# A change to a kernel

A Trainium2 kernel in Tile for eight cores. Each change is traced through the code before it is run; then its result is given, and at the end why.

## The inputs

From the reference program:

~~~python
kernel_name = 'mk_xattn_ffn_d2_seqx_r4_cc5652'
~~~

The reference program's inputs, by name, type and shape, before any split over the cores:

~~~text
x: bfloat16 [8, 512, 256]
ctx_1024: bfloat16 [8, 64, 256]
mask_Bx1x1xS2_ff0: bfloat16 [8, 1, 1, 64]
L0_xattn_wq: bfloat16 [256, 256]
L0_xattn_bq: bfloat16 [256]
L0_xattn_wk: bfloat16 [256, 256]
L0_xattn_bk: bfloat16 [256]
L0_xattn_wv: bfloat16 [256, 256]
L0_xattn_bv: bfloat16 [256]
L0_xattn_wo: bfloat16 [256, 256]
L0_xattn_bo: bfloat16 [256]
L0_ffn_w_router: bfloat16 [256]
L0_ffn_w_block: bfloat16 [256, 256]
L1_xattn_Wq: bfloat16 [256, 256]
L1_xattn_bq: bfloat16 [256]
L1_xattn_Wk: bfloat16 [256, 256]
L1_xattn_bk: bfloat16 [256]
L1_xattn_Wv: bfloat16 [256, 256]
L1_xattn_bv: bfloat16 [256]
L1_xattn_Wo: bfloat16 [256, 256]
L1_xattn_bo: bfloat16 [256]
L1_ffn_gate_w: bfloat16 [8, 256]
L1_ffn_gate_up_proj: bfloat16 [8, 2048, 256]
L1_ffn_down_proj: bfloat16 [8, 256, 1024]
~~~

## The kernel

This version passes the check below. Parts that the changes do not touch are left out, as marked.

~~~python
import contextlib
import numpy as np
import ml_dtypes
import concourse.bass as bass
from concourse import mybir
from concourse.dve_ops import TENSOR_TENSOR_REDUCE
from concourse.libnrt import CoreAddress, logical_to_physical_core_id
from concourse.replica_groups import get_dma_mask_from_physical
A = mybir.AluOpType
F = mybir.ActivationFunctionType
AX = mybir.AxisListType
f32 = mybir.dt.float32
f16 = mybir.dt.float16
bf16 = mybir.dt.bfloat16
GROUPS = [list(range(8))]
C8 = ("core_a", "core_b", "hbm")
def input_shard_spec():
    return {
        "x": (C8, None, None),
        "ctx_1024": (C8, None, None),
        "mask_Bx1x1xS2_ff0": (C8, None, None, None),
        "L1_ffn_gate_up_proj": (C8, None, None),
        "L1_ffn_down_proj": (C8, None, None),
    }
def _consts():
    p = np.arange(128)[:, None]
    c = np.arange(128)[None, :]
    ident = (p == c).astype(np.float32)
    kmask = 0.25 * (p // 16 == np.arange(8)[None, :])
    m2 = ((p >= 64) == (np.arange(32)[None, :] >= 16)).astype(np.float32)
    ind = np.zeros((128, 8, 128), np.float32)
    for j in range(8):
        ind[:, j, :] = -1.0 * ((p < 96) & (p % 32 == 1 + 2 * j + (c >= 64)))
    ones = np.ones((128, 128), np.float32)
    tri = (p < c).astype(np.float32)
    return np.concatenate([ident, kmask, m2, ind.reshape(128, -1), ones, tri], 1).astype(ml_dtypes.bfloat16)
def kernel(tc, ins, outs):
    nc = tc.nc
    out = outs[0]
    cst = nc.inline_tensor(_consts(), name="cst_tab")
    iot = nc.inline_tensor(np.arange(1, 1025, dtype=np.float16)[None, :], name="iota_tab")
    NCST = cst.shape[1]
    with tc.tile_pool(name="wp", bufs=1) as wp, tc.tile_pool(name="sp", bufs=1) as sp, \
            tc.tile_pool(name="tp", bufs=2) as tp, contextlib.ExitStack() as front:
        ps = front.enter_context(tc.tile_pool(name="ps", bufs=2, space=bass.MemoryType.PSUM))
        order = {}
        def seq(i):
            e = i.ins.engine
            if e in order:
                tc.add_manual_dep(i.ins, order[e].ins.name, mybir.DependencyInfo(mybir.DependencyClass.NoSync, mybir.DependencyReason.DATA))
            order[e] = i
            return i
        class InOrder:
            def __init__(self, eng):
                self.eng = eng
            def __getattr__(self, name):
                f = getattr(self.eng, name)
                return lambda *a, **k: seq(f(*a, **k))
        V, S, T, G = InOrder(nc.vector), InOrder(nc.scalar), InOrder(nc.tensor), InOrder(nc.gpsimd)
        def psS(dt=f32, n=1024):
            return ps.tile([128, n], dt, name="psS", tag="S", bufs=2)
        def psA(dt=f32, n=512):
            return ps.tile([128, n], dt, name="psA", tag="a", bufs=3)
        def psW(dt=f32, n=512):
            return ps.tile([128, n], dt, name="psW", tag="w", bufs=1)
        S.preload_act_table_set("natural_log_exp_and_others")
        wz = sp.tile([128, 512], bf16, name="wz", tag="jk2")
        V.memset(wz[:], 0.0)
        wzp = psW()
        for _ in range(7):
            T.matmul(wzp[:], lhsT=wz[:, 0:128], rhs=wz[:], start=True, stop=True)
        xb = sp.tile([128, 4, 256], bf16, name="xb", tag="xh", bufs=3)
        xsrc = ins["x"].rearrange("b (p j) d -> p (b j) d", p=128)
        nc.sync.dma_start(out=xb[:, 0:2], in_=xsrc[:, 0:2])
        nc.sync.dma_start(out=xb[:, 2:4], in_=xsrc[:, 2:4])
        ck = sp.tile([128, 168], bf16, name="ck")
        nc.scalar.dma_start(out=ck[:], in_=cst[:, 0:168])
        cx = sp.tile([64, 256], bf16, name="cx")
        nc.sync.dma_start(out=cx[:], in_=ins["ctx_1024"].rearrange("b k d -> (b k) d"))
        wraw = [sp.tile([128, 4, 2, 256], bf16, name="wraw0", tag="wr0"), sp.tile([128, 6, 2, 256], bf16, name="wraw1", tag="wr1")]
        wtr = sp.tile([128, 4, 2, 256], bf16, name="wtr", tag="wtr")
        slots = {"L0_xattn_wk": (0, 0), "L0_xattn_wq": (0, 1), "L0_xattn_wv": (0, 2), "L0_xattn_wo": (0, 3), "L0_ffn_w_block": (1, 4),
                 "L1_xattn_Wk": (1, 0), "L1_xattn_Wq": (1, 1), "L1_xattn_Wv": (1, 2), "L1_xattn_Wo": (1, 3)}
        def load_w(name, eng):
            a, b = slots[name]
            t = wraw[a][:, b]
            eng.dma_start(out=t, in_=ins[name].rearrange("(a p) d -> p a d", p=128))
            return t
        def load_col(name, eng):
            t = wp.tile([128, 2], bf16, name="c_" + name)
            eng.dma_start(out=t[:], in_=ins[name].rearrange("(a p) -> p a", p=128))
            return t
        def load_row(name, eng):
            t = wp.tile([128, 256], bf16, name="r_" + name)
            eng.dma_start(out=t[:], in_=ins[name][:].unsqueeze(0).to_broadcast([128, 256]))
            return t
        def load_row1(name, eng):
            t = wp.tile([1, 256], bf16, name="r_" + name)
            eng.dma_start(out=t[:], in_=ins[name][:].unsqueeze(0))
            return t
        wk0 = load_w("L0_xattn_wk", nc.scalar)
        wq0 = load_w("L0_xattn_wq", nc.scalar)
        bk0 = load_col("L0_xattn_bk", nc.sync)
        bq0 = load_col("L0_xattn_bq", nc.sync)
        gur = sp.tile([128, 16, 256], bf16, name="gur", tag="pT", bufs=2)
        gsrc = ins["L1_ffn_gate_up_proj"].rearrange("e (a p) d -> p (e a) d", p=128)
        nc.sync.dma_start(out=gur[:, 0:8], in_=gsrc[:, 0:8])
        nc.sync.dma_start(out=gur[:, 8:16], in_=gsrc[:, 8:16])
        wv0 = load_w("L0_xattn_wv", nc.sync)
        wo0 = load_w("L0_xattn_wo", nc.sync)
        ck2 = sp.tile([128, NCST - 168], bf16, name="ck2")
        nc.sync.dma_start(out=ck2[:], in_=cst[:, 168:NCST])
        mk = sp.tile([128, 64], bf16, name="mk")
        nc.sync.dma_start(out=mk[:], in_=ins["mask_Bx1x1xS2_ff0"].rearrange("b o q k -> (b o q) k").to_broadcast([128, 64]))
        bv0 = load_row1("L0_xattn_bv", nc.sync)
        bo0 = load_row1("L0_xattn_bo", nc.sync)
        wr = load_row("L0_ffn_w_router", nc.sync)
        wk1 = load_w("L1_xattn_Wk", nc.sync)
        bk1 = load_row1("L1_xattn_bk", nc.sync)
        wb = load_w("L0_ffn_w_block", nc.sync)
        wq1 = load_w("L1_xattn_Wq", nc.sync)
        bq1 = load_col("L1_xattn_bq", nc.sync)
        gw = sp.tile([8, 256], bf16, name="gw")
        nc.sync.dma_start(out=gw[:], in_=ins["L1_ffn_gate_w"][:, :])
        wo1 = load_w("L1_xattn_Wo", nc.sync)
        bo1 = load_row("L1_xattn_bo", nc.sync)
        wv1 = load_w("L1_xattn_Wv", nc.sync)
        bv1 = load_row1("L1_xattn_bv", nc.sync)
        x1 = sp.tile([128, 4, 256], f32, name="x1", tag="xf", bufs=5)
        dnr = sp.tile([128, 2, 1024], bf16, name="dnr", tag="xf", bufs=5)
        nc.sync.dma_start(out=dnr[:], in_=ins["L1_ffn_down_proj"].rearrange("e (a p) d -> p (e a) d", p=128))
        iota = sp.tile([128, 1024], f16, name="iota")
        nc.sync.dma_start(out=iota[:], in_=iot[:, :].to_broadcast([128, 1024]))
        identb = ck[:, 0:128]
        kmask = ck[:, 128:136]
        m2 = ck[:, 136:168]
        ind = ck2[:, 0:1024].rearrange("p (j c) -> p j c", j=8)
        ones = ck2[:, 1024:1152]
        tri = ck2[:, 1152:1280]
        eps = sp.tile([128, 1], f32, name="eps")
        V.memset(eps[:], 1e-5)
        msb = []
        for L in range(2):
            msb.append([])
            for h in range(2):
                t = sp.tile([128, 2, 128], bf16, name="ms%d%d" % (L, h))
                G.memset(t[:], 0.0)
                if L:
                    G.memset(t[:, :, 0:65:32], 1.0)
                msb[-1].append(t)
        ident16 = sp.tile([128, 128], f16, name="ident16")
        ident32 = sp.tile([128, 128], f32, name="ident32")
        m2f = sp.tile([128, 2], f32, name="m2f")
        G.tensor_copy(ident16[:], identb)
        G.tensor_copy(m2f[:], m2[:, 0:32:16])
        def cols_f32(b, name):
            t = sp.tile([128, 2], f32, name=name)
            G.tensor_copy(t[:], b[:])
            return t
        def evac(eng, dst, src):
            if eng is S:
                S.copy(dst, src)
            else:
                eng.tensor_copy(dst, src)
        def transpose_w(w, o, eng, pt):
            for k in range(2):
                for a in range(2):
                    T.transpose(pt[:, k * 256 + a * 128:k * 256 + (a + 1) * 128], w[:, a, k * 128:(k + 1) * 128], identb)
            if eng is not None:
                evac(eng, o.rearrange("p a d -> p (a d)"), pt[:])
        def k_mm(wkT, pk):
            for hh in range(2):
                for k in range(2):
                    T.matmul(pk[:, hh * 64:hh * 64 + 64], lhsT=wkT[:, k, hh * 128:(hh + 1) * 128], rhs=cT[:, k, 0, :], start=(k == 0), stop=(k == 1))
        def spread(kbd, hh, kt, eng):
            eng.tensor_tensor(kbd[:, hh], kt.unsqueeze(1).to_broadcast([128, 8, 64]), kmask.unsqueeze(2).to_broadcast([128, 8, 64]), op=A.mult)
        def prep_v(wvT, bv, pv):
            for k in range(2):
                T.matmul(pv[:, 0:256], lhsT=cT[:, k].rearrange("p r c -> p (r c)"), rhs=wvT[:, k, :], start=(k == 0), stop=False)
            T.matmul(pv[:, 0:256], lhsT=ones[0:1, :], rhs=bv[:], start=False, stop=True)
            return pv
        def place_v(L, pv, eng):
            vbd = wp.tile([128, 8, 34], f16, name="vbd%d" % L)
            G.tensor_copy(vbd[:, :, 32:34], m2[:, 0:32:16].unsqueeze(1).to_broadcast([128, 8, 2]))
            for i in range(2):
                o, src = vbd[:, :, i * 16:(i + 1) * 16], pv[:, 0:256].rearrange("p (j c) -> p j c", j=8)[:, :, i * 16:(i + 1) * 16]
                if eng is S:
                    S.activation(o, src, F.Copy, scale=m2f[:, i:i + 1])
                else:
                    eng.tensor_scalar(o, src, m2f[:, i:i + 1], None, A.mult)
            return vbd
        def stats(x, h, mv, o=0):
            sts = []
            for j in (2 * h - o, 2 * h + 1 - o):
                sts.append(tp.tile([128, 6], f32, name="st", bufs=4))
                V.bn_stats(sts[-1][:], x[:, j, :])
            for i in range(2):
                V.bn_aggr(mv[:, 2 * h + i, :], sts[i][:])
        def psO():
            return psS(f32, 512)[:].rearrange("p (j d) -> p j d", j=2)
        def rstd(mv, rs, a, b):
            S.activation(rs[:, a:b], mv[:, a:b, 1], F.Ln, bias=eps[:])
            S.activation(rs[:, a:b], rs[:, a:b], F.Exp, scale=-0.5)
        def nbias(mv, rs, nb, a, b):
            V.scalar_tensor_tensor(nb[:, a:b], mv[:, a:b, 0], -1.0, rs[:, a:b], A.mult, A.mult)
        def ln_tiles(name):
            return (sp.tile([128, 4, 2], f32, name="mv" + name), sp.tile([128, 4], f32, name="rs" + name),
                    sp.tile([128, 4], f32, name="nb" + name))
        def apply(o, x, rs, nb, j, eng, o_=0):
            src = x[:, j - o_, :]
            if eng is S:
                S.activation(o[:, j, :], src, F.Identity, bias=nb[:, j:j + 1], scale=rs[:, j:j + 1])
            else:
                eng.tensor_scalar(o[:, j, :], src, rs[:, j:j + 1], nb[:, j:j + 1], A.mult, A.add)
        def to_T(xn, o, h, eng):
            pt = psA(f16, 512)
            for k in range(2):
                for i in range(2):
                    T.transpose(pt[:, k * 256 + i * 128:k * 256 + (i + 1) * 128], xn[:, 2 * h + i, k * 128:(k + 1) * 128], ident16[:])
            evac(eng, o[:, :, h * 256:(h + 1) * 256], pt[:].rearrange("p (k c) -> p k c", k=2))
        def q_half(wqT, xT, qT, bqf, h, eng=V):
            pq = (psW() if h else psA(), psA())
            for hh in range(2):
                for k in range(2):
                    T.matmul(pq[hh][:, 0:256], lhsT=wqT[:, k, hh * 128:(hh + 1) * 128], rhs=xT[:, k, h * 256:(h + 1) * 256], start=(k == 0), stop=(k == 1))
            S.activation(qT[:, 0, h * 256:(h + 1) * 256], pq[0][:, 0:256], F.Identity, bias=bqf[:, 0:1])
            if eng is S:
                S.activation(qT[:, 1, h * 256:(h + 1) * 256], pq[1][:, 0:256], F.Identity, bias=bqf[:, 1:2])
            else:
                V.tensor_scalar(qT[:, 1, h * 256:(h + 1) * 256], pq[1][:, 0:256], bqf[:, 1:2], None, A.add)
        def mask_mm(mrow):
            sc = psS()
            for hh in range(2):
                T.matmul(sc[:, hh * 512:(hh + 1) * 512], lhsT=ones, rhs=mrow, start=True, stop=False)
            return sc
        def score_mm(sc, qT, kbd, j, start):
            for hh in range(2):
                T.matmul(sc[:, hh * 512:(hh + 1) * 512], lhsT=qT[:, hh, j * 128:(j + 1) * 128], rhs=kbd[:, hh].rearrange("p h k -> p (h k)"), start=start, stop=True)
        def scores(qT, kbd, mrow, j):
            sc = psS() if mrow is None else mask_mm(mrow)
            score_mm(sc, qT, kbd, j, mrow is None)
            return sc
        def rowmax(o, sc):
            V.tensor_reduce(o, sc[:].rearrange("p (h k) -> p h k", h=16), axis=AX.X, op=A.max)
        def warm(n):
            pt = psW()
            for _ in range(n):
                T.matmul(pt[:], lhsT=ones, rhs=ck2[:, 0:512], start=True, stop=True)
        def max_T(ms, mT, h, eng):
            pm = psA(bf16, 512)
            for i in range(2):
                T.transpose(pm[:, i * 128:(i + 1) * 128], ms[:, i, :], identb)
            evac(eng, mT[:, h * 256:(h + 1) * 256], pm[:, 0:256])
        def exps(kbd, qT, indL, mT, pT, h, hh):
            sT = psS()
            for i in range(4):
                o = sT[:, i * 256:(i + 1) * 256]
                T.matmul(o, lhsT=kbd[:, hh, 2 * i:2 * i + 2, :].rearrange("p h k -> p (h k)"), rhs=qT[:, hh, h * 256:(h + 1) * 256], start=True, stop=False)
                T.matmul(o, lhsT=indL[:, hh * 4 + i, :], rhs=mT[:, h * 256:(h + 1) * 256], start=False, stop=True)
            S.activation(pT[:, hh * 4:hh * 4 + 4, :].rearrange("p a c -> p (a c)"), sT[:], F.Exp)
        def pv_mm(pT, vbd, i):
            pc = psA()
            for jp in range(8):
                T.matmul(pc[:, jp * 34:(jp + 1) * 34], lhsT=pT[:, jp, i * 128:(i + 1) * 128], rhs=vbd[:, jp, :], start=True, stop=True)
            return pc[:, 0:272].rearrange("p (j c) -> p j c", j=8)
        def normalise(pcs, cn, h):
            rds = []
            for i in range(2):
                rds.append(tp.tile([128, 8, 2], f32, name="rdn"))
                V.reciprocal(rds[i][:], pcs[i][:, :, 32:34])
            for i in range(2):
                V.tensor_tensor(cn[:, 2 * h + i, :].rearrange("p (j s c) -> p j s c", j=8, s=2), pcs[i][:, :, 0:32].rearrange("p j (s c) -> p j s c", s=2), rds[i][:].unsqueeze(3).to_broadcast([128, 8, 2, 16]), op=A.mult)
        def o_mm(cT_, woT, po, h):
            for i in range(2):
                for hh in range(2):
                    T.matmul(po[:, i, :], lhsT=cT_[:, hh, (2 * h + i) * 128:(2 * h + i + 1) * 128], rhs=woT[:, hh, :], start=False, stop=(i + hh == 2))
        mine = sp.tile([128, 4096], bf16, name="mine", tag="pT", bufs=2)
        mind = sp.tile([128, 2048], bf16, name="mind", tag="xf", bufs=5)
        every = sp.tile([128, 8, 4096], bf16, name="every", tag="every", bufs=1)
        everd = sp.tile([128, 8, 2048], bf16, name="everd")
        def expert_T(n, pt, eng):
            if n < 4:
                for k in range(2):
# ... lines 284 to 298 left out
        cc = moe.enter_context(tc.collective(replica_groups=GROUPS, shared_outs=[every[:], everd[:]], sems=3))
        def send(n, dst, src):
            inc = cc.remote_dma_broadcast_einops(dst, src, remote_sem=cc.sems[n], repeat="R p f -> S p R f")
            seq(cc.triggers[-1])
            return inc
        xn0 = sp.tile([128, 4, 256], f16, name="xn0", tag="xh", bufs=3)
        xT0 = sp.tile([128, 2, 512], f16, name="xT0", tag="xT", bufs=2)
# ... lines 306 to 310 left out
        pt = psA(bf16, 512)
        for k in range(2):
            T.transpose(pt[:, k * 128:k * 128 + 64], cx[:, k * 128:(k + 1) * 128], identb[0:64, 0:64])
        cT = sp.tile([128, 2, 2, 64], bf16, name="cT")
# ... lines 315 to 326 left out
        kbd0 = wp.tile([128, 2, 8, 64], f16, name="kbd0")
        kts = [sp.tile([128, 64], f32, name="kt%d" % i) for i in range(2)]
# ... lines 329 to 335 left out
        qT0 = sp.tile([128, 2, 512], f16, name="qT0", tag="qT", bufs=1)
# ... lines 337 to 342 left out
        mf = sp.tile([128, 64], f32, name="mf")
        mh = sp.tile([128, 3, 64], bf16, name="mh")
        mr = sp.tile([128, 64], bf16, name="mr")
        ind1 = sp.tile([128, 8, 128], bf16, name="ind1")
# ... lines 347 to 359 left out
        mT0 = sp.tile([128, 512], bf16, name="mT0", tag="mT")
# ... lines 361 to 368 left out
        pT0 = [sp.tile([128, 8, 256], f16, name="pT0%d" % h, tag="pTh", bufs=2) for h in range(2)]
# ... lines 370 to 373 left out
        gst = sp.tile([8, 6], f32, name="gst")
        gmv = sp.tile([8, 2], f32, name="gmv")
        V.bn_stats(gst[:], gw[:])
        wst = sp.tile([128, 6], f32, name="wst")
        wmv = sp.tile([128, 2], f32, name="wmv")
# ... lines 379 to 381 left out
        gwc = sp.tile([8, 256], f32, name="gwc")
        wrc = sp.tile([128, 256], f32, name="wrc")
# ... lines 384 to 388 left out
        gwT = sp.tile([128, 2, 16], f16, name="gwT")
        wgT = sp.tile([128, 2, 16], f16, name="wgT")
        gtmp = sp.tile([128, 2, 16], f32, name="gtmp")
        gt2 = sp.tile([128, 2, 16], f32, name="gt2")
        wo1T = wraw[1][:, 5]
        def gate_prep1():
            pg = psW()
            for k in range(2):
                T.transpose(pg[:, k * 8:k * 8 + 8], gwc[:, k * 128:(k + 1) * 128], ident32[0:8, 0:8])
            S.copy(gtmp[:, :, 0:8], pg[:, 0:16].rearrange("p (k c) -> p k c", k=2))
            G.tensor_copy(gwT[:, :, 0:8], gtmp[:, :, 0:8])
            G.tensor_tensor(gwT[:, :, 8:16], gtmp[:, :, 0:8], gwT[:, :, 0:8], op=A.subtract)
        def gate_prep2(eng):
            pg = psW()
            for f in range(2):
                for k in range(2):
                    T.matmul(pg[:, f * 16:(f + 1) * 16], lhsT=wo1T[:, k, f * 128:(f + 1) * 128], rhs=gwT[:, k, :], start=(k == 0), stop=(k == 1))
            evac(eng, gt2[:], pg[:, 0:32].rearrange("p (k c) -> p k c", k=2))
            G.tensor_tensor(gt2[:, :, 0:8], gt2[:, :, 0:8], gt2[:, :, 8:16], op=A.add)
            G.tensor_copy(wgT[:, :, 0:8], gt2[:, :, 0:8])
            G.tensor_tensor(wgT[:, :, 8:16], gt2[:, :, 0:8], wgT[:, :, 0:8], op=A.subtract)
        cn0 = sp.tile([128, 4, 256], f16, name="cn0", tag="xh", bufs=3)
        cTx0 = sp.tile([128, 2, 512], f16, name="cTx0", tag="cTx", bufs=1)
        def residual0(po, h):
            T.matmul(po[:], lhsT=ones[0:1, :], rhs=bo0[:].unsqueeze(1).to_broadcast([1, 2, 256]), start=True, stop=False)
            for i in range(2):
                T.matmul(po[:, i, :], lhsT=identb, rhs=xb[:, 2 * h + i, :], start=False, stop=False)
        def router(j):
            jk = tp.tile([128, 256], bf16, name="jk", bufs=2)
            V.scalar_tensor_tensor(jk[:], x1[:, j, :], 1.0, wrc[:], A.mult, A.mult, accum_out=raw[:, j:j + 1])
        raw = sp.tile([128, 4], f32, name="raw")
        scr = sp.tile([128, 4], f32, name="scr")
        mv1, rs1, nb1 = ln_tiles("f")
        kbd1 = wp.tile([128, 2, 8, 64], f16, name="kbd1")
# ... lines 423 to 437 left out
        kt1 = sp.tile([128, 2, 64], f32, name="kt1")
# ... lines 439 to 451 left out
        xn1h = sp.tile([128, 4, 256], f16, name="xn1h", tag="xh", bufs=3)
        xT1 = sp.tile([128, 2, 512], f16, name="xT1", tag="xT", bufs=2)
        v1 = sp.tile([128, 4, 256], f32, name="v1", tag="xf", bufs=5)
        ges = [sp.tile([128, 2, 256], f32, name="ge%d" % h, tag="ge%d" % h) for h in range(2)]
# ... lines 456 to 463 left out
        def spread_scores(h):
            for j in (2 * h, 2 * h + 1):
                T.transpose(pb[:, j * 128:(j + 1) * 128], scr[:, j:j + 1].to_broadcast([128, 128]), ident32[:])
        def block(h):
            ph = psS(f32, 512)
            for i in range(2):
                j = h * 2 + i
                for k in range(2):
                    T.matmul(ph[:, i * 256:(i + 1) * 256], lhsT=xT1[:, k, j * 128:(j + 1) * 128], rhs=wb[:, k, :], start=(k == 0), stop=(k == 1))
            return ph
        def v1_add(j):
            G.tensor_tensor(v1[:, j, :], x1[:, j, :], xn1h[:, j, :], op=A.add)
        def ge_sub(j):
            G.tensor_tensor(ges[j // 2][:, j % 2, :], ges[j // 2][:, j % 2, :], xn1h[:, j, :], op=A.subtract)
# ... lines 478 to 504 left out
        rank = sp.tile([128, 4], f32, name="rank")
        sel = sp.tile([128, 4], f32, name="sel")
        def ranks(h, between=lambda: None):
            for j in (2 * h, 2 * h + 1):
                if j % 2:
                    between()
                jk2 = sp.tile([128, 512], bf16, name="jk2%d" % j, tag="jk2" if j % 2 else "jk3")
                V.tensor_scalar(jk2[:], pb[:], scr[:, j:j + 1], 0.0, A.is_gt, A.add, accum_out=rank[:, j:j + 1])
            V.tensor_scalar(sel[:, 2 * h:2 * h + 2], rank[:, 2 * h:2 * h + 2], 383.5, None, A.is_lt)
        ranks(0)
        warm(2)
        x2 = sp.tile([128, 4, 256], f32, name="x2", tag="xf", bufs=5)
        mv2, rs2, nb2 = ln_tiles("a1")
        def merge(j):
            V.scalar_tensor_tensor(x2[:, j, :], ges[j // 2][:, j % 2, :], sel[:, j:j + 1], v1[:, j, :], A.mult, A.add)
# ... lines 520 to 522 left out
        xr1 = sp.tile([128, 4, 256], f32, name="xr1", tag="xf", bufs=5)
        x3 = sp.tile([128, 4, 256], f32, name="x3", tag="xf", bufs=5)
        xn2 = sp.tile([128, 4, 256], f16, name="xn2", tag="xh", bufs=3)
        xT2 = sp.tile([128, 2, 512], f16, name="xT2", tag="xT", bufs=2)
        hl = sp.tile([128, 2, 4, 256], f16, name="hl", tag="pT", bufs=2)
        mrow = mr[:].unsqueeze(1).to_broadcast([128, 8, 64])
        def split_residual(j):
            G.tensor_tensor(xr1[:, j, :], x2[:, j, :], bo1[:], op=A.add)
            G.tensor_copy(hl[:, 0, j, :], xr1[:, j, :])
            G.tensor_tensor(hl[:, 1, j, :], xr1[:, j, :], hl[:, 0, j, :], op=A.subtract)
# ... lines 533 to 545 left out
        qT1 = sp.tile([128, 2, 512], f16, name="qT1", tag="qT", bufs=1)
# ... lines 547 to 560 left out
        mx = [sp.tile([128, 2, 16], f32, name="mx%d" % h) for h in range(2)]
        r1 = [sp.tile([128, 2, 16], f32, name="r1%d" % h) for h in range(2)]
        def split_max(h):
            ms = msb[1][h]
            G.tensor_copy(ms[:, :, 1:17], mx[h][:])
            G.tensor_tensor(r1[h][:], mx[h][:], ms[:, :, 1:17], op=A.subtract)
            G.tensor_copy(ms[:, :, 33:49], r1[h][:])
            G.tensor_tensor(ms[:, :, 65:81], r1[h][:], ms[:, :, 33:49], op=A.subtract)
        for j in range(4):
            split_residual(j)
# ... lines 571 to 573 left out
        xhl = [sp.tile([128, 2, 2, 256], f16, name="xhl%d" % h, tag="ge%d" % h) for h in range(2)]
        def residual_T(h, part, eng, pt):
            for k in range(2):
                for i in range(2):
                    T.transpose(pt[:, k * 256 + i * 128:k * 256 + (i + 1) * 128], hl[:, part, 2 * h + i, k * 128:(k + 1) * 128], ident16[:])
            evac(eng, xhl[h][:, part].rearrange("p k c -> p (k c)"), pt[:])
        mT1 = sp.tile([128, 512], bf16, name="mT1", tag="mT")
        sc.append(scores(qT1, kbd1, mrow, 2))
        rowmax(mx[1][:, 0, :], sc[2])
        residual_T(0, 0, S, psW(f16, 512))
        sc.append(scores(qT1, kbd1, mrow, 3))
        inc2 = send(2, everd[:], mind[:])
        max_T(msb[1][0], mT1, 0, S)
# ... lines 587 to 589 left out
        pT1 = [sp.tile([128, 8, 256], f16, name="pT1%d" % h, tag="pTh", bufs=2) for h in range(2)]
# ... lines 591 to 600 left out
        def residual1(h):
            po.append(psO())
            for part in range(2):
                T.matmul(po[h][:], lhsT=ident16[:], rhs=hl[:, part, 2 * h:2 * h + 2, :], start=(part == 0), stop=False)
        residual1(0)
        cn1 = sp.tile([128, 4, 256], f16, name="cn1", tag="xh", bufs=3)
        cTx1 = sp.tile([128, 2, 512], f16, name="cTx1", tag="cTx", bufs=1)
        lg = sp.tile([128, 4, 8], f32, name="lg")
        top = sp.tile([128, 4, 8], f32, name="top")
        def gate(h):
            pl = psW()
            for i in range(2):
                j = 2 * h + i
                mm = [(xhl[h][:, part, k, i * 128:(i + 1) * 128], gwT[:, k, :]) for part in range(2) for k in range(2)]
                mm += [(cTx1[:, hh, j * 128:(j + 1) * 128], wgT[:, hh, :]) for hh in range(2)]
                for n, (l, r) in enumerate(mm):
                    T.matmul(pl[:, i * 16:(i + 1) * 16], lhsT=l, rhs=r, start=(n == 0), stop=(n == len(mm) - 1))
            V.tensor_reduce(lg[:, 2 * h:2 * h + 2, :], pl[:, 0:32].rearrange("p (a s e) -> p a e s", a=2, s=2), axis=AX.X, op=A.add)
            for j in (2 * h, 2 * h + 1):
                V.max(top[:, j, :], lg[:, j, :])
        normalise(pcs, cn1, 0)
        pcs = [pv_mm(pT1[1], vbd1, 0), pv_mm(pT1[1], vbd1, 1)]
# ... lines 623 to 627 left out
        o_mm(cTx1, wo1, po[0], 0)
        S.copy(x3[:, 0:2, :], po[0][:])
        mv3, rs3, nb3 = ln_tiles("g")
        gate(1)
        sl = sp.tile([128, 4, 8], f32, name="sl")
        slb = sp.tile([128, 4, 8], bf16, name="slb")
        e1 = sp.tile([128, 4, 8], f32, name="e1")
        V.tensor_tensor(slb[:], lg[:], top[:, :, 1:2].to_broadcast([128, 4, 8]), op=A.is_ge)
        stats(x3, 0, mv3)
        pr = psA()
        o_mm(cTx1, wo1, po[1], 1)
        for j in range(4):
            T.matmul(pr[:, 32:40], lhsT=ones, rhs=slb[:, j, :], start=(j == 0), stop=(j == 3))
        T.matmul(pr[:, 0:32], lhsT=tri, rhs=slb[:].rearrange("p j e -> p (j e)"), start=True, stop=False)
        for j in range(3):
            T.matmul(pr[:, 8 * (j + 1):32], lhsT=ones, rhs=slb[:, j:j + 1, :].to_broadcast([128, 3 - j, 8]), start=False, stop=(j == 2))
        warm(11)
        S.copy(x3[:, 2:4, :], po[1][:])
        rstd(mv3, rs3, 0, 2)
        V.tensor_tensor(sl[:], lg[:], top[:, :, 1:2].to_broadcast([128, 4, 8]), op=A.is_ge)
        ni = sp.tile([1, 8], mybir.dt.int32, name="ni")
        V.tensor_scalar(ni[:], pr[0:1, 32:40], 1.0, None, A.max)
        rl = sp.tile([128, 4, 8], f32, name="rl")
        V.scalar_tensor_tensor(rl[:], pr[:, 0:32].rearrange("p (j e) -> p j e", j=4), 1.0, sl[:], A.add, A.mult)
        nbias(mv3, rs3, nb3, 0, 2)
        xn3h = sp.tile([128, 4, 256], bf16, name="xn3h", tag="xh", bufs=3)
        apply(xn3h, x3, rs3, nb3, 0, S)
        apply(xn3h, x3, rs3, nb3, 1, S)
        stats(x3, 1, mv3)
        rstd(mv3, rs3, 2, 4)
        ET = mybir.EngineType
        def counts(engines):
            _, cnt = nc.values_load_multi_w_load_instructions(ni[0:1, 0:8], engines=engines, min_val=1, max_val=512, skip_runtime_bounds_check_because='counts are clamped when they are written')
            return cnt
        def shapes(eng_, cnt):
            lst = []
            for q in range(2):
                rr = [eng_.shape_register(q * 4 + i) for i in range(4)]
                eng_.move_shape(rr, [[(1, cnt[q * 4 + i])] for i in range(4)])
                lst += rr
            return lst
        sV = shapes(nc.vector, counts([ET.DVE]))
        P = [sp.tile([128, 4, 512], bf16, name="P%d" % i, tag="pTh", bufs=2) for i in range(2)]
        def onehot(e, tiles=range(4)):
            for j in tiles:
                seq(nc.vector.tensor_scalar(P[e % 2][:, j, :].shape_from_register(sV[e]), iota[:, 0:512].shape_from_register(sV[e]), rl[:, j, e:e + 1], None, A.is_equal))
        onehot(0, (0, 1))
        nbias(mv3, rs3, nb3, 2, 4)
        onehot(0, (2, 3))
        apply(xn3h, x3, rs3, nb3, 2, S)
        apply(xn3h, x3, rs3, nb3, 3, V)
        S.preload_act_table_set("silu_and_others")
        cn8 = sp.tile([128, 8], f32, name="cn8")
        V.tensor_copy(cn8[:], pr[:, 32:40])
        dd = sp.tile([128, 4], f32, name="dd")
        cnt = counts([ET.PE, ET.Activation])
        sT, s1 = shapes(nc.tensor, cnt), shapes(nc.scalar, cnt)
        w1 = sp.tile([128, 4], f32, name="w1")
        V, S, T, G = nc.vector, nc.scalar, nc.tensor, nc.gpsimd
        cc.wait_inc(cc.sems[0], inc0, acquire=[every[:, :, 0:2048]])
        cc.wait_inc(cc.sems[1], inc1, acquire=[every[:, :, 2048:4096]])
        cc.wait_inc(cc.sems[2], inc2, acquire=[everd[:]])
        moe.close()
        front.close()
        ps2 = front.enter_context(tc.tile_pool(name="ps2", bufs=2, space=bass.MemoryType.PSUM))
        pg0 = ps2.tile([128, 2, 512], f32, name="psG", tag="gu", bufs=3)
        def psY(dt=f32, n=512):
            return ps2.tile([128, n], dt, name="psY", tag="y", bufs=2)
        xg = [sp.tile([128, 2, 512], bf16, name="xg%d" % i, tag=t, bufs=1) for i, t in enumerate(("qT", "cTx"))]
        sgt = [sp.tile([128, 2, 512], bf16, name="sg%d" % i, tag="xT", bufs=2) for i in range(2)]
        actt = [sp.tile([128, 8, 512], bf16, name="act%d" % i, tag="pT", bufs=2) for i in range(2)]
        yl2 = sp.tile([128, 2, 2, 512], bf16, name="yl", tag="wtr")
        yl = [yl2[:, i] for i in range(2)]
        yT = sp.tile([128, 2, 1536], bf16, name="yT", tag="wr1")
        seq(G.memset(yl2[:], 0.0))
        def gather(e, eng):
            for k in range(2):
                px = psY()
                for j in range(4):
                    seq(T.matmul(px[:].shape_from_register(sT[e]), lhsT=xn3h[:, j, k * 128:(k + 1) * 128], rhs=P[e % 2][:, j, :].shape_from_register(sT[e]), start=(j == 0), stop=(j == 3)))
                o = xg[e % 2][:, k, :]
                if eng is S:
                    seq(S.activation(o.shape_from_register(s1[e]), px[:].shape_from_register(s1[e]), F.Copy))
                else:
                    seq(V.tensor_copy(o.shape_from_register(sV[e]), px[:].shape_from_register(sV[e])))
        def gate_up(e, it):
            sg = sgt[it // 2 % 2][:, it % 2, :]
            pg = ps2.tile([128, 2, 512], f32, name="psG", tag="gu", bufs=3) if e + it else pg0
            for half in range(2):
                for k in range(2):
                    c0 = (half * 2 + it // 4) * 1024 + k * 512 + it % 4 * 128
                    seq(T.matmul(pg[:, half, :].shape_from_register(sT[e]), lhsT=every[:, e, c0:c0 + 128], rhs=xg[e % 2][:, k, :].shape_from_register(sT[e]), start=(k == 0), stop=(k == 1)))
            seq(S.activation(sg.shape_from_register(s1[e]), pg[:, 0, :].shape_from_register(s1[e]), F.Silu))
            seq(V.custom_op(TENSOR_TENSOR_REDUCE, out=actt[e % 2][:, it, :].shape_from_register(sV[e]), in0=pg[:, 1, :].shape_from_register(sV[e]), in1=sg.shape_from_register(sV[e]), s1=1.0))
        def down(e):
            for k in range(2):
                py = psY()
                for it in range(8):
                    seq(T.matmul(py[:].shape_from_register(sT[e]), lhsT=everd[:, e, it * 256 + k * 128:it * 256 + (k + 1) * 128], rhs=actt[e % 2][:, it, :].shape_from_register(sT[e]), start=(it == 0), stop=(it == 7)))
                seq(S.activation(yl[e % 2][:, k, :].shape_from_register(s1[e]), py[:].shape_from_register(s1[e]), F.Copy))
        def pack(e):
            seq(V.tensor_copy(yT[:, :, bass.ds(offs[e], 512)], yl[e % 2]))
        o2 = sp.tile([128, 3, 8], f32, name="o2")
        off = o2[:, 1, :]
        def offsets():
            oi = sp.tile([1, 8], mybir.dt.int32, name="oi")
            seq(V.memset(o2[:, 0, 0:1], 0.0))
            seq(V.tensor_copy(o2[:, 0, 1:8], cn8[:, 0:7]))
            for i, d in enumerate((1, 2, 4)):
                a_, b_ = o2[:, i % 2, :], o2[:, (i + 1) % 2, :]
                seq(V.tensor_copy(b_[:, 0:d], a_[:, 0:d]))
                seq(V.tensor_tensor(b_[:, d:8], a_[:, d:8], a_[:, 0:8 - d], op=A.add))
            seq(V.tensor_scalar(oi[:], off[0:1, :], 1024.0, None, A.min))
            return nc.values_load_multi_w_load_instructions(oi[0:1, 0:8], engines=[ET.DVE], min_val=0, max_val=1024, skip_runtime_bounds_check_because='counts are clamped when they are written')[1]
        gk = sp.tile([128, 4, 8], f32, name="gk")
        g1 = sp.tile([128, 4, 8], f32, name="g1")
        gs = sp.tile([128, 2, 4], f32, name="gs")
        w2 = sp.tile([128, 4], f32, name="w2")
        def choices():
            seq(V.tensor_tensor(dd[:], top[:, :, 1], top[:, :, 0], op=A.subtract))
            seq(V.tensor_tensor(dd[:], dd[:], rs3[:], op=A.mult))
            seq(V.tensor_tensor(gk[:], rl[:], off.unsqueeze(1).to_broadcast([128, 4, 8]), op=A.add))
            seq(V.tensor_tensor(e1[:], lg[:], top[:, :, 0:1].to_broadcast([128, 4, 8]), op=A.is_ge))
            seq(V.tensor_tensor(g1[:], gk[:], e1[:], op=A.mult))
            seq(V.tensor_reduce(gs[:, 0, :], g1[:], axis=AX.X, op=A.add))
            seq(V.tensor_tensor(sl[:], sl[:], e1[:], op=A.subtract))
            seq(V.tensor_tensor(g1[:], gk[:], sl[:], op=A.mult))
            seq(V.tensor_reduce(gs[:, 1, :], g1[:], axis=AX.X, op=A.add))
            seq(S.activation(w2[:], dd[:], F.Tanh, scale=0.5))
            seq(V.tensor_scalar(w1[:], w2[:], -0.5, 0.5, A.mult, A.add))
            seq(V.tensor_scalar(w2[:], w2[:], 0.5, 0.5, A.mult, A.add))
        Pw = [sp.tile([128, 4, 512], f16, name="Pw%d" % i, tag="xf", bufs=5) for i in range(2)]
        PT = [sp.tile([128, 4, 512], f16, name="PT%d" % i, tag="xf", bufs=5) for i in range(2)]
        q1 = sp.tile([128, 512], f16, name="q1", tag="jk2")
        q2 = sp.tile([128, 512], f16, name="q2", tag="jk3")
        def combine_weights(i, j, eng):
            q = q1 if eng is V else q2
            w = Pw[i][:, j, :]
            io = iota[:, i * 512:(i + 1) * 512]
            return (lambda: seq(eng.tensor_scalar(q[:], io, gs[:, 0, j:j + 1], w1[:, j:j + 1], A.is_equal, A.mult)),
                    lambda: seq(eng.tensor_scalar(w, io, gs[:, 1, j:j + 1], w2[:, j:j + 1], A.is_equal, A.mult)),
                    lambda: seq(eng.tensor_tensor(w, q[:], w, op=A.add)))
        def combine_T(i, c):
            pt = psY(f16, 512)
            for j in range(4):
                seq(T.transpose(pt[:, j * 128:(j + 1) * 128], Pw[i][:, j, c * 128:(c + 1) * 128], ident16[:]))
            seq(S.copy(PT[i][:, c, :], pt[:]))
        fill = {}
        n = 0
        for i, j in ((0, 0), (0, 1), (0, 2), (1, 0), (1, 1)):
            for f in combine_weights(i, j, V):
                fill.setdefault((1 + n // 4, 1 + 2 * (n % 4)), []).append(f)
                n += 1
        for n in range(8):
            fill.setdefault((5 + n // 3, 1 + 2 * (n % 3)), []).append(lambda i=n // 4, c=n % 4: combine_T(i, c))
        Y = sp.tile([128, 8, 256], bf16, name="Y", tag="wr0")
        def unpack(c, eng):
            pt = psY(bf16, 512)
            for i in range(2):
                for k in range(2):
                    seq(T.transpose(pt[:, i * 256 + k * 128:i * 256 + (k + 1) * 128], yT[:, k, (c + i) * 128:(c + i + 1) * 128], identb))
            o = Y[:, c:c + 2, :]
            src = pt[:].rearrange("p (a d) -> p a d", a=2)
            seq(S.copy(o, src) if eng is S else V.tensor_copy(o, src))
        for n in range(2):
            fill.setdefault((7, 4 + 2 * n), []).append(lambda c=2 * n: unpack(c, V))
        gather(0, V)
        onehot(1)
        for e in range(8):
            for it in range(8):
                gate_up(e, it)
                if e and it == 1:
                    down(e - 1)
                if it == 3:
                    if e:
                        pack(e - 1)
                    else:
                        offs = offsets()
                if it == 4 and e < 7:
                    gather(e + 1, S)
                for f in fill.get((e, it), ()):
                    f()
            if e == 0:
                choices()
                for i, j in ((0, 3), (1, 2), (1, 3)):
                    for f in combine_weights(i, j, G):
                        f()
            if e < 6:
                onehot(e + 2)
        pos = [ps2.tile([128, 2, 512], f32, name="psG", tag="gu", bufs=3)[:, 0, 0:256] for _ in range(3)]
        ob = sp.tile([128, 1024], bf16, name="ob", tag="xh", bufs=3)
        def combine(j, half):
            for c in range(4 * half, 4 * half + 4):
                seq(T.matmul(pos[j], lhsT=PT[half][:, c % 4, j * 128:(j + 1) * 128], rhs=Y[:, c, :], start=(c == 0), stop=(c == 7)))
        combine(0, 0)
        combine(1, 0)
        down(7)
        pack(7)
        combine(2, 0)
        unpack(4, V)
        unpack(6, S)
        pos.append(psY()[:, 0:256])
        combine(3, 0)
        for j in range(4):
            combine(j, 1)
            seq(V.tensor_tensor(ob[:, j * 256:(j + 1) * 256], pos[j], x3[:, j, :], op=A.add))
        fin = sp.tile([128, 8, 4, 256], bf16, name="fin", tag="every", bufs=1)
        def peer(arm, r):
            node = arm.logical - arm.logical % 8
            return CoreAddress.from_physical(logical_to_physical_core_id(node + r, arm.node_id_4)), logical_to_physical_core_id(node + r, arm.node_id_4)
        ov = out.rearrange("b (p j) d -> p b j d", p=128)
        with tc.collective(replica_groups=GROUPS, shared_outs=[fin[:]], sems=7) as cc:
            for arm in tc.SwitchCoreId([mybir.EngineType.Pool, mybir.EngineType.SP, mybir.EngineType.Activation]):
                me = arm.logical % 8
                if me:
                    to, phys = peer(arm, 0)
                    mask = get_dma_mask_from_physical(int(arm) % 128, phys)
                    for j in range(4):
                        cc.remote_dma(fin[:, me, j, :], ob[:, j * 256:(j + 1) * 256], remote_sem=cc.sems[me - 1], pid=to.pnc, routing_id=to.rid, dma_engine_mask=mask)
                else:
                    nc.scalar.dma_start(out=ov[:, 0], in_=ob[:].rearrange("p (j d) -> p j d", j=4))
                    cc.wait_entry_barrier(synchronizes=[fin[:]])
# ... lines 850 to 852 left out
                    for r in range(1, 8):
                        eng = (nc.gpsimd, nc.sync, nc.scalar)[r % 3]
                        eng.dma_start(out=ov[:, r], in_=fin[:, r])
~~~

## The check

Each version is built for the chip and then run in the instruction-level simulator with its race detector on. The run must end, and the outputs must be finite and agree with the reference within bounds. A version can fail by a data race, a semaphore race, a deadlock, NaN or inf, wrong values, a read of memory that it has not written, or a refusal by the build. The simulator fills memory that was never written with NaN and refuses most reads of bytes that still belong to an earlier tile. Tile gives a tile its slot at its first write; tiles of one tag take their slots in the order in which the code first writes them, while other ready work may be reordered; a deadlock over slots is found when the kernel is built.

## Change 1, to the kernel above

~~~diff
--- before.py
+++ after.py
@@ -38,10 +38,10 @@
     nc = tc.nc
     out = outs[0]
     cst = nc.inline_tensor(_consts(), name="cst_tab")
-    iot = nc.inline_tensor(np.arange(1, 1025, dtype=np.float16)[None, :], name="iota_tab")
+    iot = nc.inline_tensor(np.arange(1, 513, dtype=np.float16)[None, :], name="iota_tab")
     NCST = cst.shape[1]
     with tc.tile_pool(name="wp", bufs=1) as wp, tc.tile_pool(name="sp", bufs=1) as sp, \
-            tc.tile_pool(name="tp", bufs=2) as tp, contextlib.ExitStack() as front:
+            tc.tile_pool(name="tp", bufs=2) as tp, tc.tile_pool(name="dp", bufs=1, space=bass.MemoryType.DRAM) as dp, contextlib.ExitStack() as front:
         ps = front.enter_context(tc.tile_pool(name="ps", bufs=2, space=bass.MemoryType.PSUM))
         order = {}
         def seq(i):
@@ -129,8 +129,8 @@
         x1 = sp.tile([128, 4, 256], f32, name="x1", tag="xf", bufs=5)
         dnr = sp.tile([128, 2, 1024], bf16, name="dnr", tag="xf", bufs=5)
         nc.sync.dma_start(out=dnr[:], in_=ins["L1_ffn_down_proj"].rearrange("e (a p) d -> p (e a) d", p=128))
-        iota = sp.tile([128, 1024], f16, name="iota")
-        nc.sync.dma_start(out=iota[:], in_=iot[:, :].to_broadcast([128, 1024]))
+        iota = sp.tile([128, 512], f16, name="iota")
+        nc.sync.dma_start(out=iota[:], in_=iot[:, :].to_broadcast([128, 512]))
         identb = ck[:, 0:128]
         kmask = ck[:, 128:136]
         m2 = ck[:, 136:168]
@@ -631,6 +631,10 @@
         gate(1)
         sl = sp.tile([128, 4, 8], f32, name="sl")
         slb = sp.tile([128, 4, 8], bf16, name="slb")
+        yl2 = sp.tile([128, 2, 2, 512], bf16, name="yl", tag="wtr")
+        G.memset(yl2[:], 0.0)
+        wt = sp.tile([128, 2, 4, 2], f32, name="wt")
+        G.iota(wt[:, :, :, 0], pattern=[[0, 2], [128, 4]], base=1, channel_multiplier=1, allow_small_or_imprecise_dtypes=True)
         e1 = sp.tile([128, 4, 8], f32, name="e1")
         V.tensor_tensor(slb[:], lg[:], top[:, :, 1:2].to_broadcast([128, 4, 8]), op=A.is_ge)
         stats(x3, 0, mv3)
@@ -649,6 +653,8 @@
         V.tensor_scalar(ni[:], pr[0:1, 32:40], 1.0, None, A.max)
         rl = sp.tile([128, 4, 8], f32, name="rl")
         V.scalar_tensor_tensor(rl[:], pr[:, 0:32].rearrange("p (j e) -> p j e", j=4), 1.0, sl[:], A.add, A.mult)
+        cn8 = sp.tile([128, 8], f32, name="cn8")
+        V.tensor_copy(cn8[:], pr[:, 32:40])
         nbias(mv3, rs3, nb3, 0, 2)
         xn3h = sp.tile([128, 4, 256], bf16, name="xn3h", tag="xh", bufs=3)
         apply(xn3h, x3, rs3, nb3, 0, S)
@@ -677,12 +683,57 @@
         apply(xn3h, x3, rs3, nb3, 2, S)
         apply(xn3h, x3, rs3, nb3, 3, V)
         S.preload_act_table_set("silu_and_others")
-        cn8 = sp.tile([128, 8], f32, name="cn8")
-        V.tensor_copy(cn8[:], pr[:, 32:40])
+        o2 = sp.tile([128, 3, 8], f32, name="o2")
+        off = o2[:, 1, :]
+        oi = sp.tile([1, 8], mybir.dt.int32, name="oi")
+        G.memset(o2[:, 0, 0:1], 0.0)
+        G.tensor_copy(o2[:, 0, 1:8], cn8[:, 0:7])
+        for i, d in enumerate((1, 2, 4)):
+            a_, b_ = o2[:, i % 2, :], o2[:, (i + 1) % 2, :]
+            G.tensor_copy(b_[:, 0:d], a_[:, 0:d])
+            G.tensor_tensor(b_[:, d:8], a_[:, d:8], a_[:, 0:8 - d], op=A.add)
+        G.tensor_scalar(oi[:], off[0:1, :], 1024.0, None, A.min)
+        offs = nc.values_load_multi_w_load_instructions(oi[0:1, 0:8], engines=[ET.DVE], min_val=0, max_val=1024, skip_runtime_bounds_check_because='counts are clamped when they are written')[1]
         dd = sp.tile([128, 4], f32, name="dd")
+        gk = sp.tile([128, 4, 8], f32, name="gk")
+        g1 = sp.tile([128, 2, 4, 8], f32, name="g1")
+        gs = sp.tile([128, 2, 4], f32, name="gs")
+        gi = [sp.tile([128, 2, 4], mybir.dt.int32, name="gi%d" % i) for i in range(2)]
+        w2 = sp.tile([128, 4], f32, name="w2")
+        G.tensor_tensor(dd[:], top[:, :, 1], top[:, :, 0], op=A.subtract)
+        G.tensor_tensor(dd[:], dd[:], rs3[:], op=A.mult)
+        S.activation(w2[:], dd[:], F.Tanh, scale=0.5)
+        V.tensor_tensor(e1[:], lg[:], top[:, :, 0:1].to_broadcast([128, 4, 8]), op=A.is_ge)
+        G.tensor_tensor(gk[:], rl[:], off.unsqueeze(1).to_broadcast([128, 4, 8]), op=A.add)
+        G.tensor_tensor(sl[:], sl[:], e1[:], op=A.subtract)
+        G.tensor_tensor(g1[:, 0], gk[:], e1[:], op=A.mult)
+        G.tensor_tensor(g1[:, 1], gk[:], sl[:], op=A.mult)
+        for n in (4, 2):
+            G.tensor_tensor(g1[:, :, :, 0:n], g1[:, :, :, 0:n], g1[:, :, :, n:2 * n], op=A.add)
+        G.tensor_tensor(gs[:], g1[:, :, :, 0], g1[:, :, :, 1], op=A.add)
+        G.tensor_scalar(wt[:, 0, :, 1], w2[:], -0.5, 0.5, A.mult, A.add)
+        G.tensor_scalar(wt[:, 1, :, 1], w2[:], 0.5, 0.5, A.mult, A.add)
+        G.tensor_scalar(gs[:], gs[:], -1.0, 1023.0, A.add, A.min)
+        idx = sp.tile([128, 8], mybir.dt.uint32, name="idx")
+        G.tensor_copy(gi[0][:], gs[:])
+        V.tensor_scalar(gi[1][:], gi[0][:], 7, None, A.logical_shift_right)
+        V.tensor_scalar(gi[0][:], gi[0][:], 127, 3, A.bitwise_and, A.logical_shift_left)
+        V.tensor_tensor(idx[:], gi[0][:].rearrange("p a j -> p (a j)"), gi[1][:].rearrange("p a j -> p (a j)"), op=A.bitwise_or)
+        tab = dp.tile([1024, 2], f32, name="tab")
+        puts = []
+        for n in range(8):
+            puts.append(G.indirect_dma_start(out=tab[:, :], out_offset=bass.IndirectOffsetOnAxis(ap=idx[:, n:n + 1], axis=0), in_=wt[:, n // 4, n % 4, :], in_offset=None))
+            for p_ in puts[:-1]:
+                tc.declare_no_dep(puts[-1].ins, p_.ins)
+        tw = sp.tile([128, 8, 2], f32, name="tw")
+        got = nc.sync.dma_start(out=tw[:], in_=tab[:].rearrange("(p c) t -> p c t", p=128))
+        for p_ in puts:
+            tc.add_manual_dep(got.ins, p_.ins.name, mybir.DependencyInfo(mybir.DependencyClass.Sync, mybir.DependencyReason.DATA))
+        PT = [sp.tile([128, 4, 512], f16, name="PT%d" % i, tag="xf", bufs=5) for i in range(2)]
+        for c in range(8):
+            G.tensor_scalar(PT[c // 4][:, c % 4, :], iota[:], tw[:, c, 0:1], tw[:, c, 1:2], A.is_equal, A.mult)
         cnt = counts([ET.PE, ET.Activation])
         sT, s1 = shapes(nc.tensor, cnt), shapes(nc.scalar, cnt)
-        w1 = sp.tile([128, 4], f32, name="w1")
         V, S, T, G = nc.vector, nc.scalar, nc.tensor, nc.gpsimd
         cc.wait_inc(cc.sems[0], inc0, acquire=[every[:, :, 0:2048]])
         cc.wait_inc(cc.sems[1], inc1, acquire=[every[:, :, 2048:4096]])
@@ -696,10 +747,8 @@
         xg = [sp.tile([128, 2, 512], bf16, name="xg%d" % i, tag=t, bufs=1) for i, t in enumerate(("qT", "cTx"))]
         sgt = [sp.tile([128, 2, 512], bf16, name="sg%d" % i, tag="xT", bufs=2) for i in range(2)]
         actt = [sp.tile([128, 8, 512], bf16, name="act%d" % i, tag="pT", bufs=2) for i in range(2)]
-        yl2 = sp.tile([128, 2, 2, 512], bf16, name="yl", tag="wtr")
         yl = [yl2[:, i] for i in range(2)]
         yT = sp.tile([128, 2, 1536], bf16, name="yT", tag="wr1")
-        seq(G.memset(yl2[:], 0.0))
         def gather(e, eng):
             for k in range(2):
                 px = psY()
@@ -727,59 +776,7 @@
                 seq(S.activation(yl[e % 2][:, k, :].shape_from_register(s1[e]), py[:].shape_from_register(s1[e]), F.Copy))
         def pack(e):
             seq(V.tensor_copy(yT[:, :, bass.ds(offs[e], 512)], yl[e % 2]))
-        o2 = sp.tile([128, 3, 8], f32, name="o2")
-        off = o2[:, 1, :]
-        def offsets():
-            oi = sp.tile([1, 8], mybir.dt.int32, name="oi")
-            seq(V.memset(o2[:, 0, 0:1], 0.0))
-            seq(V.tensor_copy(o2[:, 0, 1:8], cn8[:, 0:7]))
-            for i, d in enumerate((1, 2, 4)):
-                a_, b_ = o2[:, i % 2, :], o2[:, (i + 1) % 2, :]
-                seq(V.tensor_copy(b_[:, 0:d], a_[:, 0:d]))
-                seq(V.tensor_tensor(b_[:, d:8], a_[:, d:8], a_[:, 0:8 - d], op=A.add))
-            seq(V.tensor_scalar(oi[:], off[0:1, :], 1024.0, None, A.min))
-            return nc.values_load_multi_w_load_instructions(oi[0:1, 0:8], engines=[ET.DVE], min_val=0, max_val=1024, skip_runtime_bounds_check_because='counts are clamped when they are written')[1]
-        gk = sp.tile([128, 4, 8], f32, name="gk")
-        g1 = sp.tile([128, 4, 8], f32, name="g1")
-        gs = sp.tile([128, 2, 4], f32, name="gs")
-        w2 = sp.tile([128, 4], f32, name="w2")
-        def choices():
-            seq(V.tensor_tensor(dd[:], top[:, :, 1], top[:, :, 0], op=A.subtract))
-            seq(V.tensor_tensor(dd[:], dd[:], rs3[:], op=A.mult))
-            seq(V.tensor_tensor(gk[:], rl[:], off.unsqueeze(1).to_broadcast([128, 4, 8]), op=A.add))
-            seq(V.tensor_tensor(e1[:], lg[:], top[:, :, 0:1].to_broadcast([128, 4, 8]), op=A.is_ge))
-            seq(V.tensor_tensor(g1[:], gk[:], e1[:], op=A.mult))
-            seq(V.tensor_reduce(gs[:, 0, :], g1[:], axis=AX.X, op=A.add))
-            seq(V.tensor_tensor(sl[:], sl[:], e1[:], op=A.subtract))
-            seq(V.tensor_tensor(g1[:], gk[:], sl[:], op=A.mult))
-            seq(V.tensor_reduce(gs[:, 1, :], g1[:], axis=AX.X, op=A.add))
-            seq(S.activation(w2[:], dd[:], F.Tanh, scale=0.5))
-            seq(V.tensor_scalar(w1[:], w2[:], -0.5, 0.5, A.mult, A.add))
-            seq(V.tensor_scalar(w2[:], w2[:], 0.5, 0.5, A.mult, A.add))
-        Pw = [sp.tile([128, 4, 512], f16, name="Pw%d" % i, tag="xf", bufs=5) for i in range(2)]
-        PT = [sp.tile([128, 4, 512], f16, name="PT%d" % i, tag="xf", bufs=5) for i in range(2)]
-        q1 = sp.tile([128, 512], f16, name="q1", tag="jk2")
-        q2 = sp.tile([128, 512], f16, name="q2", tag="jk3")
-        def combine_weights(i, j, eng):
-            q = q1 if eng is V else q2
-            w = Pw[i][:, j, :]
-            io = iota[:, i * 512:(i + 1) * 512]
-            return (lambda: seq(eng.tensor_scalar(q[:], io, gs[:, 0, j:j + 1], w1[:, j:j + 1], A.is_equal, A.mult)),
-                    lambda: seq(eng.tensor_scalar(w, io, gs[:, 1, j:j + 1], w2[:, j:j + 1], A.is_equal, A.mult)),
-                    lambda: seq(eng.tensor_tensor(w, q[:], w, op=A.add)))
-        def combine_T(i, c):
-            pt = psY(f16, 512)
-            for j in range(4):
-                seq(T.transpose(pt[:, j * 128:(j + 1) * 128], Pw[i][:, j, c * 128:(c + 1) * 128], ident16[:]))
-            seq(S.copy(PT[i][:, c, :], pt[:]))
         fill = {}
-        n = 0
-        for i, j in ((0, 0), (0, 1), (0, 2), (1, 0), (1, 1)):
-            for f in combine_weights(i, j, V):
-                fill.setdefault((1 + n // 4, 1 + 2 * (n % 4)), []).append(f)
-                n += 1
-        for n in range(8):
-            fill.setdefault((5 + n // 3, 1 + 2 * (n % 3)), []).append(lambda i=n // 4, c=n % 4: combine_T(i, c))
         Y = sp.tile([128, 8, 256], bf16, name="Y", tag="wr0")
         def unpack(c, eng):
             pt = psY(bf16, 512)
@@ -798,22 +795,14 @@
                 gate_up(e, it)
                 if e and it == 1:
                     down(e - 1)
-                if it == 3:
-                    if e:
-                        pack(e - 1)
-                    else:
-                        offs = offsets()
+                if it == 3 and e:
+                    pack(e - 1)
                 if it == 4 and e < 7:
                     gather(e + 1, S)
+                if it % 2 and e < 6:
+                    onehot(e + 2, (it // 2,))
                 for f in fill.get((e, it), ()):
                     f()
-            if e == 0:
-                choices()
-                for i, j in ((0, 3), (1, 2), (1, 3)):
-                    for f in combine_weights(i, j, G):
-                        f()
-            if e < 6:
-                onehot(e + 2)
         pos = [ps2.tile([128, 2, 512], f32, name="psG", tag="gu", bufs=3)[:, 0, 0:256] for _ in range(3)]
         ob = sp.tile([128, 1024], bf16, name="ob", tag="xh", bufs=3)
         def combine(j, half):
~~~

### Trace

**Step 1. The hunks in order.**
- `iot` and `iota` shrink from 1024 to 512 entries, and a DRAM pool `dp` is opened.
- `yl2` (tag `wtr`) and its memset move up after `gate(1)`. `wt` [128,2,4,2] f32 is new, its column 0 filled by `G.iota`.
- `cn8` moves up, still a vector copy out of `pr`.
- `offsets()` and `choices()` become straight code, mostly on G. New: `gi`, `idx`, DRAM `tab` [1024,2], eight scatters, load `tw`, and `PT` (tag `xf`) built by G.
- `w1`, `Pw`, `q1`, `q2`, `combine_weights` and `combine_T` go.
- In the expert loop `onehot(e+2)` is spread over odd `it`, and `fill` keeps only `unpack`.

**Step 2. Does any reader still need iota above 512?** `onehot` slices `iota[:, 0:512]`. The other reader, `iota[:, i * 512:(i + 1) * 512]`, was in `combine_weights`, now gone. The new reader `G.tensor_scalar(PT[c // 4][:, c % 4, :], iota[:], ...)` has a 512-wide output. The values 1..512 are exact in f16. Shapes agree.

**Step 3. yl2 in tag wtr.** `wtr` is 4·2·256·2 = 4096 bytes, and `yl2` is 2·2·512·2 = 4096. The memset waits for the last accessor of `wtr`. From `gate(1)` on, no printed line names `wtr`, and `o_mm(cTx1, wo1, ...)` reads `wraw[1]`. The earlier uses are in omitted lines, which precede this write in code. `pack` copies all 512 columns of `yl`, with columns beyond the count coming from the zeros. The memset still precedes `down(0)`.

**Step 4. Offsets on G.** `o2[:,0,0]` is 0 and `o2[:,0,1:8]` is `cn8[:,0:7]`.
- Trip d=1 reads row 0 and writes row 1: column 0 copied, columns 1..7 added.
- Trip d=2 reads row 1 and writes row 0. Trip d=4 reads row 0 and writes row 1.

`off` is row 1, the full exclusive sum. No operand is in PSUM, because the copy out of `pr` stays on V. G to G dependencies stay in the same partitions, so each Q7 core reads its own bytes. `oi` goes to DVE registers across engines, a dependency Tile guards. `pack` finds `offs` in the kernel scope, defined before the loop.

**Step 5. Slot numbers.** `rl` is (exclusive rank + 1)·sl, hence 1..count for a chosen pair. `gk` adds `off`. `g1[:,0]` keeps the top expert and `g1[:,1]` the second, after `sl` loses `e1`. `rl` read `sl` earlier, and the later write of `sl` is an ordered WAR. The eight columns fold 4, then 2, then `g1[...,0] + g1[...,1]`. Each in-place add writes exactly its first input's addresses. `gs` has shape [128,2,4] and values 1..1024, then 0..1023 after `-1.0`. The cap at 1023 does nothing here.

**Step 6. Does the index match the readback?** For slot 300: 300>>7 = 2, (300&127)<<3 = 44·8 = 352, and the OR gives 354. `"(p c) t -> p c t"` with c=8 puts row 354 at p=44, c=2. `Y[:, c]` holds columns c·128+p of `yT`, and 2·128+44 = 300. Slot 0 gives row 0. Slot 1023 gives 127·8+7 = 1023. The ANDed part has low three bits 0 and the shifted part is 0..7, so OR merges them. `gi[1]` is computed before `gi[0]` is overwritten. The bit operations run on V with 32-bit integers, where the Trainium skill's page on DVE scalar operands and raw-bit mode says AND, OR and logical shifts are exact. The types int32 and uint32 have the same width.

**Step 7. Is any row of tab unwritten when it is read?** Each core holds 4·128 = 512 tokens, each with two choices, so 1024 entries. Expert counts sum to 1024, and the offsets pack them without gaps, so the slots 0..1023 appear once each. The eight scatters of 128 rows fill the table. This needs no exact tie in the logits at second place, and a tie would have disturbed the old slot assignment too. No duplicate index exists inside one DMA, the condition the Trainium skill's DMA page sets for scatters.

**Step 8. Contents.** `wt[p,a,j,0]` = 1 + p + 128j by the pattern `[[0, 2], [128, 4]]`. Entry n of `idx` is a·4+j and takes `wt[:, n // 4, n % 4, :]`: n=0 is (0,0), n=5 is (1,1), n=7 is (1,3). Weight 0 is 0.5−0.5·tanh, larger for the top expert since `dd` is negative, and equals the old `w1`. Weight 1 is the old `w2`. `PT` column t is set where t+1 equals the stored token number, and `combine` takes columns j·128..j·128+127. The old transpose gave the same matrix, with one f16 rounding of the weight.

**Step 9. Are the scatters ordered against each other and the load?** `tc.declare_no_dep(puts[-1].ins, p_.ins)` drops ordering among them, so up to eight DMAs write `tab` together. By step 7 their rows are disjoint. A detector that takes the whole of `tab[:, :]` for each would see overlapping writes, while one that uses the resolved rows would see none. The Trainium skill does not say. On the load side, no queue orders the scatters before the load, so the load needs a wait that covers all their completions. `for p_ in puts: tc.add_manual_dep(got.ins, ..., DependencyClass.Sync, ...)` names all eight. `tw` is then awaited by G before `PT`. The load is ordered after every writer.

**Step 10. Do the PT slots or queues lock?** Tag `xf` has five slots of 4096 bytes. Order of first writes: `x1`, `dnr`, `v1`, `x2`, `mind`, `xr1`, `x3`, `PT0`, `PT1`. When `PT0` is written, `v1`, `x2` and `xr1` have had their printed readers (`merge`, `split_residual`), and only `x3` must persist. Two slots are available even with `mind` held by its send. The chain is `top` on V, `dd` on G, Tanh on S, `wt` on G, `gi[0]` on G, `idx` on V, scatters, load on sync, `PT` on G. Each link points backward in every engine's order. All sends were issued earlier, so no peer waits on this chain.

**Step 11. The spread onehot.** At e=0, `it` = 1,3,5,7 write j = 0..3 of `P[0]`, whose reader `gather(0, V)` came before the loop. At e=3 `onehot(5)` writes `P[1]`, last read by `gather(3)` at e=2, `it` 4. At e=5 `onehot(7)` finishes at `it` 7, before `gather(7)` at e=6, `it` 4. `gather(e + 1)` reads the other buffer meanwhile.

**Step 12. Space and leftovers.** `iota` gives back 1024 bytes, and `wt`, `tw`, `idx`, `gi` and the larger `g1` add about 350. No remaining line uses `w1`, `Pw`, `q1` or `q2`. Tanh still follows the `silu_and_others` preload, as Silu does.

**Step 13. Weighing.** No step ends in a certain fault. The riskiest new access is the set of concurrent scatters into `tab` and the load behind them. The eight Sync edges close the load, and the distinct indices of step 7 close the overlap. What remains is how the detector treats indirect writes, and whether the builder takes the mixed int32/uint32 OR. The forecast is a pass.

Verdict before the run: it passes the check (chance of passing: 71 in 100).

### Result

The version was refused by the build.

~~~text
AssertionError: tensor_tensor: the bit-vector op bitwise_or needs in0, in1 and out of the same dtype (or, for a shift of a 64-bit in0, a uint32 in1), got in0 dt.int32, in1 dt.int32 and out dt.uint32 (neuron-cc: its ISA check s3s3d3_tt_src_dst_dtype fails with "inst failed assertion check")
~~~

## Trying a fix

The message refuses a tensor_tensor with bitwise_or whose in0 and in1 are int32 and whose out is uint32. The only such call is V.tensor_tensor(idx[:], gi[0]..., gi[1]..., op=A.bitwise_or). The change allocates both gi tiles as int32 and idx as uint32. Step 13 left this mix open, and step 6 leaned on equal width, but the check asks for equal dtypes. Making gi uint32 matches all three and leaves idx, the offsets of the scatters, as it is. Both tensor_scalar bit operations touch gi only, and the values 0..1023 fit. A second fault of the change stands behind it: tc.declare_no_dep(puts[-1].ins, p_.ins) lacks the keyword argument reason, which the call requires. The repair supplies one that states the disjoint rows.

~~~diff
--- before.py
+++ after.py
@@ -699,5 +699,5 @@
         g1 = sp.tile([128, 2, 4, 8], f32, name="g1")
         gs = sp.tile([128, 2, 4], f32, name="gs")
-        gi = [sp.tile([128, 2, 4], mybir.dt.int32, name="gi%d" % i) for i in range(2)]
+        gi = [sp.tile([128, 2, 4], mybir.dt.uint32, name="gi%d" % i) for i in range(2)]
         w2 = sp.tile([128, 4], f32, name="w2")
         G.tensor_tensor(dd[:], top[:, :, 1], top[:, :, 0], op=A.subtract)
@@ -725,5 +725,5 @@
             puts.append(G.indirect_dma_start(out=tab[:, :], out_offset=bass.IndirectOffsetOnAxis(ap=idx[:, n:n + 1], axis=0), in_=wt[:, n // 4, n % 4, :], in_offset=None))
             for p_ in puts[:-1]:
-                tc.declare_no_dep(puts[-1].ins, p_.ins)
+                tc.declare_no_dep(puts[-1].ins, p_.ins, reason="the scatters write disjoint rows of tab")
         tw = sp.tile([128, 8, 2], f32, name="tw")
         got = nc.sync.dma_start(out=tw[:], in_=tab[:].rearrange("(p c) t -> p c t", p=128))
~~~

With gi in uint32 the OR has one dtype throughout, no tile changes size, and no value in gs is negative. The reason argument completes the call for each pair of scatters. The risks are the float-to-uint32 copy on G, the unordered scatters into tab if their whole destination counts as written, and the xf slots for PT. Distinct rows and the eight Sync edges to the load make a pass somewhat likelier than not. Chance of passing: 62 in 100.

The patched version passed the check.

The patched version built and passed the simulator check; it was not run on a chip. The dtype change cures the fault for the check and gives up no overlap and no part of the change. Declaring `idx` int32 instead would also match the three operands, but whether the scatters take such offsets is untested. The `reason=` hunk was not tested alone, so the printed runs do not prove that the call needs it.

## Why change 1 failed

The deciding rule comes from the message: a bit-vector `tensor_tensor` needs one dtype for in0, in1 and out, and equal width is not enough. The one exception it names, a uint32 in1 for a shift of a 64-bit in0, does not apply to this OR. Before the change the printed code had no bitwise operation, so nothing there could break it. The Trainium skill's page on raw-bit mode says that stream converters pass raw bits. That agrees with a rule against mixed types; the rule itself is taken from the message.

On a chip. The build refuses this version, so no program exists and nothing reaches a chip.

The trace in hindsight. Step 6 went wrong at the close. It ended with "The types int32 and uint32 have the same width", taking equal width for legality. Exact results, for which it cited the raw-bit page, do not settle which dtype pairs the builder accepts. Step 13 did name "whether the builder takes the mixed int32/uint32 OR" as open, but left it as a remainder under a forecast of a pass.

Step 10 holds smaller slips that do not bear on the refusal. It lists `x1` before `dnr` among the first writes of tag `xf`, but the load of `dnr` is printed directly after the two declarations and no write of `x1` is printed before it. It also says that all sends were issued earlier and no peer waits on this chain, although the closing `cc.remote_dma` sends of `ob` depend on `PT` through `combine`, and core 0 needs their data in `fin`. That wait closes no cycle.

Step 3 is also wrong to say that the columns of `yl` beyond the count come from the zeros. That holds for experts 0 and 1. From expert 2 on, `yl[e % 2]` can still hold columns of expert e - 2 there, since the memset runs once. This does no harm: the next `pack` starts at the end of the count and overwrites them in `yT`, and what expert 7 leaves lies past the 1024 columns that `unpack` reads.

The rows 0 to 1023 of step 7 and the `onehot` order of step 11 hold, and the additions of step 12 come to 352 bytes. The doubt in step 9 over eight scatters into `tab` named no certain fault. The patched version has the same scatters, apart from the `reason=` on their `declare_no_dep` calls, and was not flagged in the simulator.

To carry over. When a change adds a bitwise or shift `tensor_tensor`, write down the declared dtype of in0, in1 and out and require all three to be identical, except that a shift of a 64-bit in0 may take a uint32 in1; int32 beside uint32 is a mismatch even though the bits would be the same.
